# Hybrid image network: conditional convolution, selective scan, Fourier mixing, quantised feed-forward

A Trainium2 kernel in Tile, and a series of changes to it. Each change is traced through the code, then its result is given.

The kernel handles images in pairs, in two phases joined by the DRAM tensor `mid`. In `phase_one`, `layer0` runs a routed convolution block whose nine `outs` come from `gp`, a pool of 14 slots; `prepare`, `run_scans` and `finish` then do normalisation, four-direction scans, output norm and MLP. `alternate` interleaves, section by section at each `yield`, `finish` of one pair with `layer0` of the next. In `phase_two`, two layers of Fourier mixing by DFT matmuls and a float8 feed-forward are applied. Semaphores are generated from tracked tile accesses, a slot is released after its tile's last access, and the Activation engine keeps code order in `phase_one`.

## The inputs

The reference program's inputs, by name, type and shape:

~~~text
x: float32 [64, 96, 28, 28]
L0_conv_r_w1: float32 [24, 96]
L0_conv_r_b1: float32 [24]
L0_conv_r_w2: float32 [4, 24]
L0_conv_r_b2: float32 [4]
L0_conv_exp_w: float32 [576, 96]
L0_conv_bn1_g: float32 [576]
L0_conv_bn1_b: float32 [576]
L0_conv_bn1_m: float32 [576]
L0_conv_bn1_v: float32 [576]
L0_conv_dw_w: float32 [4, 576, 5, 5]
L0_conv_bn2_g: float32 [576]
L0_conv_bn2_b: float32 [576]
L0_conv_bn2_m: float32 [576]
L0_conv_bn2_v: float32 [576]
L0_conv_se_w1: float32 [24, 576]
L0_conv_se_b1: float32 [24]
L0_conv_se_w2: float32 [576, 24]
L0_conv_se_b2: float32 [576]
L0_conv_pw_w: float32 [4, 96, 576]
L0_conv_bn3_g: float32 [96]
L0_conv_bn3_b: float32 [96]
L0_conv_bn3_m: float32 [96]
L0_conv_bn3_v: float32 [96]
L1_conv_norm1_g: float32 [96]
L1_conv_norm1_b: float32 [96]
L1_conv_in_proj_w: float32 [384, 96]
L1_conv_in_proj_b: float32 [384]
L1_conv_conv_w: float32 [192, 1, 3, 3]
L1_conv_conv_b: float32 [192]
L1_conv_x_proj_w: float32 [4, 38, 192]
L1_conv_dt_projs_w: float32 [4, 192, 6]
L1_conv_dt_projs_b: float32 [4, 192]
L1_conv_A_logs: float32 [4, 192, 16]
L1_conv_Ds: float32 [4, 192]
L1_conv_out_norm_g: float32 [192]
L1_conv_out_norm_b: float32 [192]
L1_conv_out_proj_w: float32 [96, 192]
L1_conv_out_proj_b: float32 [96]
L1_conv_norm2_g: float32 [96]
L1_conv_norm2_b: float32 [96]
L1_conv_mlp_w1: float32 [384, 96]
L1_conv_mlp_b1: float32 [384]
L1_conv_mlp_w2: float32 [96, 384]
L1_conv_mlp_b2: float32 [96]
L2_attn_w1: float32 [192, 96]
L2_attn_bn1_gamma: float32 [192]
L2_attn_bn1_beta: float32 [192]
L2_attn_bn1_mean: float32 [192]
L2_attn_bn1_var: float32 [192]
L2_attn_r: float32 [192, 192]
L2_attn_i: float32 [192, 192]
L2_attn_rb: float32 [192]
L2_attn_ib: float32 [192]
L2_attn_w2: float32 [96, 192]
L2_attn_bn2_gamma: float32 [96]
L2_attn_bn2_beta: float32 [96]
L2_attn_bn2_mean: float32 [96]
L2_attn_bn2_var: float32 [96]
L2_ffn_W1: float32 [384, 96]
L2_ffn_b1: float32 [384]
L2_ffn_W2: float32 [96, 384]
L2_ffn_b2: float32 [96]
L3_attn_w1: float32 [192, 96]
L3_attn_bn1_gamma: float32 [192]
L3_attn_bn1_beta: float32 [192]
L3_attn_bn1_mean: float32 [192]
L3_attn_bn1_var: float32 [192]
L3_attn_r: float32 [192, 192]
L3_attn_i: float32 [192, 192]
L3_attn_rb: float32 [192]
L3_attn_ib: float32 [192]
L3_attn_w2: float32 [96, 192]
L3_attn_bn2_gamma: float32 [96]
L3_attn_bn2_beta: float32 [96]
L3_attn_bn2_mean: float32 [96]
L3_attn_bn2_var: float32 [96]
L3_ffn_W1: float32 [384, 96]
L3_ffn_b1: float32 [384]
L3_ffn_W2: float32 [96, 384]
L3_ffn_b2: float32 [96]
~~~

## The kernel

This version passes the check below.

~~~python
from contextlib import ExitStack
import numpy as np
import concourse.bass as bass
import concourse.tile as tile
from concourse import mybir
from concourse._compat import with_exitstack
F32 = mybir.dt.float32
BF16 = mybir.dt.bfloat16
F16 = mybir.dt.float16
F8 = mybir.dt.float8e5
AF = mybir.ActivationFunctionType
ALU = mybir.AluOpType
AX = mybir.AxisListType
ET = mybir.EngineType
PSUM = bass.MemoryType.PSUM
C = 96
HW = 28
L = HW * HW
HALF = L // 2
DI = 192
NS = 16
KB = 99
NKC = 4
NJ = 7
TJ = 112
EXP_LN = "natural_log_exp_and_others"
SPANS = ((0, 512), (512, L))
class Act:
    def __init__(self, nc):
        self.nc = nc
        self.current = None
    def __call__(self, out, in_, func, **kw):
        if func in (AF.Exp, AF.Ln):
            if self.current != EXP_LN:
                self.nc.scalar.preload_act_table_set(EXP_LN)
            self.current = EXP_LN
        elif func in (AF.Silu, AF.Gelu):
            self.current = func
        elif func is AF.Sqrt:
            self.current = func
        self.nc.scalar.activation(out, in_, func, **kw)
def halves(t):
    return t.rearrange("p (a b) -> p a b", a=2)
def image(t):
    return t.rearrange("p (h w) -> p h w", w=HW)
def inverse_root(nc, act, r, v, sums, scale):
    nc.vector.tensor_scalar(halves(v), sums, scale, 1e-5, ALU.mult, ALU.add)
    act(r, v, AF.Ln)
    act(r, r, AF.Exp, scale=-0.5)
    nc.gpsimd.tensor_mul(v, v, r)
    nc.vector.scalar_tensor_tensor(v, v, -0.5, r, ALU.mult, ALU.mult)
    nc.vector.scalar_tensor_tensor(r, v, 1.5, r, ALU.add, ALU.mult)
def batch_norm(nc, act, pool, par, p, n, eps, name):
    s = pool.tile([p, n], F32, name=f"{name}_s")
    b = pool.tile([p, n], F32, name=f"{name}_b")
    act(s, par[:, 3, :], AF.Sqrt, bias=eps[:p])
    nc.vector.reciprocal(s, s)
    nc.vector.tensor_mul(s, s, par[:, 0, :])
    nc.vector.tensor_mul(b, par[:, 2, :], s)
    nc.vector.tensor_sub(b, par[:, 1, :], b)
    return s, b
def phase_one(ctx, tc, act, a, mid, npairs):
    nc = tc.nc
    cst = ctx.enter_context(tc.tile_pool(name="cst", bufs=1))
    resp = ctx.enter_context(tc.tile_pool(name="resp", bufs=2))
    gp = ctx.enter_context(tc.tile_pool(name="gp", bufs=14))
    s1 = ctx.enter_context(tc.tile_pool(name="s1", bufs=1))
    s2 = ctx.enter_context(tc.tile_pool(name="s2", bufs=2))
    s3 = ctx.enter_context(tc.tile_pool(name="s3", bufs=3))
    pb2 = ctx.enter_context(tc.tile_pool(name="pb2", bufs=2, space=PSUM))
    pb1 = ctx.enter_context(tc.tile_pool(name="pb1", bufs=2, space=PSUM))
    py = ctx.enter_context(tc.tile_pool(name="py", bufs=1, space=PSUM))
    def load(name, dtype=F32):
        src = a[name]
        t = cst.tile(list(src.shape), dtype, name=f"c_{name}")
        nc.sync.dma_start(t, src)
        return t
    def const(p, value, name):
        t = cst.tile([p, 1], F32, name=name)
        nc.vector.memset(t, value)
        return t
    eps3 = const(128, 1e-3, "eps3")
    eps5 = const(128, 1e-5, "eps5")
    one = const(128, 1.0, "one")
    ident = load("ident")
    sel = load("sel", BF16)
    ones = cst.tile([128, 128], F32, name="ones")
    nc.vector.memset(ones, 1.0)
    row_b, col_b = [], []
    for b in range(2):
        t = cst.tile([128, 128], F32, name=f"row_b{b}")
        nc.vector.memset(t, 0.0)
        nc.vector.memset(t[64 * b : 64 * b + 64, :], 1.0)
        row_b.append(t)
        t = cst.tile([128, 128], F32, name=f"col_b{b}")
        nc.vector.memset(t, 0.0)
        nc.vector.memset(t[:, 64 * b : 64 * b + 64], 1.0)
        col_b.append(t)
    block = cst.tile([128, 128], F32, name="block")
    nc.vector.memset(block, 0.0)
    for b in range(2):
        nc.vector.memset(block[64 * b : 64 * b + 64, 64 * b : 64 * b + 64], 1.0)
    r_w1, r_b1, r_w2 = load("r_w1"), load("r_b1"), load("r_w2")
    r_b2 = cst.tile([128, 4], F32, name="r_b2")
    nc.sync.dma_start(r_b2, a["r_b2"].partition_broadcast(128))
    exp_w, dw_w, pw_w = load("exp_w"), load("dw_w"), load("pw_w")
    bn1_s, bn1_b = batch_norm(nc, act, cst, load("bn1"), 128, 5, eps3, "bn1")
    bn2_s, bn2_b = batch_norm(nc, act, cst, load("bn2"), 128, 5, eps3, "bn2")
    bn3_s, bn3_b = batch_norm(nc, act, cst, load("bn3"), C, 1, eps3, "bn3")
    se_w1, se_b1, se_w2, se_b2 = load("se_w1"), load("se_b1"), load("se_w2"), load("se_b2")
    pads = []
    for i in range(3):
        t = cst.tile([128, HW + 4, HW + 4], F32, name=f"pad{i}")
        nc.gpsimd.memset(t, 0.0)
        pads.append(t)
    mean_s = cst.tile([128, 2], F32, name="mean_s")
    nc.vector.memset(mean_s, 0.0)
    wp_s = cst.tile([128, 2, C], F32, name="wp_s")
    nc.vector.memset(wp_s, 0.0)
    vecs = load("vecs1")
    n1_g, n1_b, op_b, n2_g, n2_b, m_b2 = (vecs[:, i : i + 1] for i in range(6))
    in_w, in_b = load("in_w"), load("in_b")
    cv_w, cv_b = load("cv_w"), load("cv_b")
    xp_w, dt_w = load("xp_w"), load("dt_w")
    A = load("A_logs")
    act(A, A, AF.Exp)
    nc.vector.tensor_scalar_mul(A, A, -1.0)
    D4, Ds = load("Ds"), cst.tile([128, 2], F32, name="Ds_sum")
    nc.vector.reduce_sum(Ds, D4, axis=AX.X)
    on = load("on")
    op_w = load("op_w")
    m_w1, m_b1, m_w2 = load("m_w1"), load("m_b1"), load("m_w2")
    pad3 = []
    for i in range(2):
        t = cst.tile([128, HW + 2, HW + 2], F32, name=f"pad3_{i}")
        nc.gpsimd.memset(t, 0.0)
        pad3.append(t)
    dts = cst.tile([128, L], F32, name="dts")
    nc.gpsimd.memset(dts, 1.0)
    def layer0(p):
        x = resp.tile([C, 2, L], F32, name="x")
        nc.sync.dma_start(x, a["x"][2 * p : 2 * p + 2].rearrange("b c n -> c b n"))
        pool = s1.tile([C, 2], F32, name="pool")
        nc.vector.reduce_sum(pool, x, axis=AX.X)
        ph = pb1.tile([128, 512], F32, name="b1")
        nc.tensor.matmul(ph[:24, :2], r_w1, pool, start=True, stop=True)
        hdn = s1.tile([24, 2], F32, name="hdn")
        act(hdn, ph[:24, :2], AF.Relu, bias=r_b1, scale=1.0 / L)
        hb = s1.tile([24, 2, 128], F32, name="hb")
        nc.vector.tensor_copy(hb, hdn[:, :, None].broadcast_to([24, 2, 128]))
        pl = pb1.tile([128, 512], F32, name="b1")
        for b in range(2):
            nc.tensor.matmul(pl[:, 4 * b : 4 * b + 4], hb[:, b, :], r_w2, start=True, stop=True)
        rw = s1.tile([128, 2, 4], F32, name="rw")
        nc.vector.tensor_add(
            rw, pl[:, :8].rearrange("p (b e) -> p b e", b=2), r_b2[:, None, :].broadcast_to([128, 2, 4])
        )
        red = s1.tile([128, 2], F32, name="red")
        nc.vector.reduce_max(red, rw, axis=AX.X)
        nc.vector.tensor_sub(rw, rw, red[:, :, None].broadcast_to([128, 2, 4]))
        act(rw, rw, AF.Exp)
        nc.vector.reduce_sum(red, rw, axis=AX.X)
        nc.vector.reciprocal(red, red)
        nc.vector.tensor_mul(rw, rw, red[:, :, None].broadcast_to([128, 2, 4]))
        rws = s1.tile([128, 4], F32, name="rws")
        for b in range(2):
            nc.vector.tensor_copy(rws[64 * b : 64 * b + 64, :], rw[64 * b : 64 * b + 64, b, :])
        def mix(out, of, weights):
            for e in range(4):
                if e == 0:
                    nc.vector.tensor_scalar_mul(out, of(e), weights(e))
                else:
                    nc.vector.scalar_tensor_tensor(out, of(e), weights(e), out, ALU.mult, ALU.add)
        kb = s1.tile([128, 9, 25], F32, name="kb")
        wp = s1.tile([128, 8, C], F32, name="wp")
        for b in range(2):
            w = lambda e, b=b: rw[:, b, e : e + 1]
            mix(kb[:, 4 * b : 4 * b + 4, :], lambda e: dw_w[:, e, 0:4, :], w)
            mix(wp[:, 4 * b : 4 * b + 4, :], lambda e: pw_w[:, e, 0:4, :], w)
        mix(kb[:, 8, :], lambda e: dw_w[:, e, 4, :], lambda e: rws[:, e : e + 1])
        for b in range(2):
            r = slice(64 * b, 64 * b + 64)
            mix(wp_s[r, b, :], lambda e, r=r: pw_w[r, e, 4, :], lambda e, r=r: rws[r, e : e + 1])
        yield
        sums = s1.tile([128, 9], F32, name="sums")
        outs = [None] * 9
        for n, i in enumerate([8, 0, 1, 2, 3, 4, 5, 6, 7]):
            c = 4 if i == 8 else i % 4
            pe = pb2.tile([128, 1024], F32, name="b2")
            for lo, hi in SPANS:
                if i == 8:
                    for b in range(2):
                        nc.tensor.matmul(
                            pe[64 * b : 64 * b + 64, lo:hi], exp_w[:, 512:576], x[:, b, lo:hi],
                            start=True, stop=True,
                        )
                else:
                    nc.tensor.matmul(
                        pe[:, lo:hi], exp_w[:, 128 * c : 128 * c + 128], x[:, i // 4, lo:hi],
                        start=True, stop=True,
                    )
            pad = pads[n % len(pads)]
            act(
                pad[:, 2 : 2 + HW, 2 : 2 + HW], image(pe[:, :L]), AF.Silu,
                scale=bn1_s[:, c : c + 1], bias=bn1_b[:, c : c + 1],
            )
            o = gp.tile([128, L], F32, name="g")
            outs[i] = o
            if i in VECTOR_TILES:
                for t in range(25):
                    view = pad[:, t // 5 : t // 5 + HW, t % 5 : t % 5 + HW]
                    tap = kb[:, i, t : t + 1]
                    if t == 0:
                        nc.vector.tensor_scalar_mul(image(o), view, tap)
                    else:
                        nc.vector.scalar_tensor_tensor(image(o), view, tap, image(o), ALU.mult, ALU.add)
                src = o
                dst = o
            else:
                pc = pb2.tile([128, 2, 512], F32, name="b2")
                for dy in range(5):
                    dg = s3.tile([128, 5, 128], F32, name="dg")
                    nc.gpsimd.tensor_mul(
                        dg,
                        ident[:, None, :].broadcast_to([128, 5, 128]),
                        kb[:, i, 5 * dy : 5 * dy + 5, None].broadcast_to([128, 5, 128]),
                    )
                    for h in range(2):
                        for dx in range(5):
                            nc.tensor.matmul(
                                pc[:, h, :HALF].rearrange("p (h w) -> p h w", w=HW),
                                dg[:, dx, :],
                                pad[:, 14 * h + dy : 14 * h + dy + 14, dx : dx + HW],
                                start=(dy == 0 and dx == 0),
                                stop=(dy == 4 and dx == 4),
                            )
                src, dst = pc[:, :, :HALF], halves(o)
            act(
                dst, src, AF.Silu, scale=bn2_s[:, c : c + 1], bias=bn2_b[:, c : c + 1],
                accum_out=sums[:, i : i + 1],
            )
            yield
        for b in range(2):
            r = slice(64 * b, 64 * b + 64)
            nc.vector.tensor_copy(mean_s[r, b : b + 1], sums[r, 8:9])
        pz = pb1.tile([128, 512], F32, name="b1")
        for b in range(2):
            for c in range(5):
                rhs = mean_s[:, b : b + 1] if c == 4 else sums[:, 4 * b + c : 4 * b + c + 1]
                nc.tensor.matmul(pz[:24, b : b + 1], se_w1[:, c, :], rhs, start=(c == 0), stop=(c == 4))
        z = s1.tile([24, 2], F32, name="z")
        act(z, pz[:24, :2], AF.Silu, bias=se_b1, scale=1.0 / L)
        pg = pb1.tile([128, 512], F32, name="b1")
        for c in range(5):
            nc.tensor.matmul(pg[:, 2 * c : 2 * c + 2], se_w2[:, c, :], z, start=True, stop=True)
        gate = s1.tile([128, 5, 2], F32, name="gate")
        nc.vector.tensor_add(
            gate, pg[:, :10].rearrange("p (c b) -> p c b", b=2), se_b2[:, :, None].broadcast_to([128, 5, 2])
        )
        act(gate, gate, AF.Exp, scale=-1.0)
        nc.vector.tensor_scalar_add(gate, gate, 1.0)
        nc.vector.reciprocal(gate, gate)
        for b in range(2):
            v = wp[:, 4 * b : 4 * b + 4, :]
            nc.vector.tensor_mul(v, v, gate[:, 0:4, b : b + 1].broadcast_to([128, 4, C]))
            r = slice(64 * b, 64 * b + 64)
            nc.vector.tensor_scalar_mul(wp_s[r, b, :], wp_s[r, b, :], gate[r, 4, b : b + 1])
        for b in range(2):
            for h in range(2):
                cols = slice(HALF * h, HALF * h + HALF)
                pp = pb1.tile([128, 512], F32, name="b1")
                for c in range(5):
                    w = wp_s[:, b, :] if c == 4 else wp[:, 4 * b + c, :]
                    o = outs[8] if c == 4 else outs[4 * b + c]
                    nc.tensor.matmul(pp[:C, :HALF], w, o[:, cols], start=(c == 0), stop=(c == 4))
                y = s2.tile([C, HALF], F32, name="y0")
                act(y, pp[:C, :HALF], AF.Identity, scale=bn3_s, bias=bn3_b)
                nc.gpsimd.tensor_add(x[:, b, cols], x[:, b, cols], y)
        yield x
    def norm(src, out, gain, shift):
        pm = pb2.tile([128, 2, 512], F32, name="b2")
        for h in range(2):
            nc.tensor.matmul(pm[:C, h, :HALF], ones[:C, :C], src[:, HALF * h : HALF * h + HALF], start=True, stop=True)
        nc.vector.scalar_tensor_tensor(halves(out), pm[:C, :, :HALF], -1.0 / C, halves(src), ALU.mult, ALU.add)
        sq = s1.tile([128, L], F32, name="sq")
        act(sq[:C], out, AF.Square)
        pv = pb2.tile([128, 2, 512], F32, name="b2")
        for h in range(2):
            nc.tensor.matmul(pv[:C, h, :HALF], ones[:C, :C], sq[:C, HALF * h : HALF * h + HALF], start=True, stop=True)
        r = s1.tile([128, L], F32, name="r")
        inverse_root(nc, act, r[:C], sq[:C], pv[:C, :, :HALF], 1.0 / C)
        nc.vector.tensor_mul(out, out, r[:C])
        nc.vector.tensor_scalar(out, out, gain, shift, ALU.mult, ALU.add)
    def kind(T):
        return T // 2
    def in_proj(xn, T, z):
        base = DI if z else 0
        pt = pb2.tile([128, 1024], F32, name="b2")
        for lo, hi in SPANS:
            if T < 2:
                nc.tensor.matmul(pt[:, lo:hi], in_w[:, base : base + 128], xn[:, T, lo:hi], start=True, stop=True)
            else:
                for b in range(2):
                    nc.tensor.matmul(
                        pt[64 * b : 64 * b + 64, lo:hi], in_w[:, base + 128 : base + DI], xn[:, b, lo:hi],
                        start=True, stop=True,
                    )
        return pt
    def prepare(x):
        xn = s1.tile([C, 2, L], F32, name="xn")
        for b in range(2):
            norm(x[:, b, :], xn[:, b, :], n1_g, n1_b)
        xi, zs = [], []
        for T in range(3):
            t = kind(T)
            pt = in_proj(xn, T, False)
            pad = pad3[T % 2]
            act(pad[:, 1 : 1 + HW, 1 : 1 + HW], image(pt[:, :L]), AF.Identity, bias=in_b[:, t : t + 1])
            o = gp.tile([128, L], F32, name="g")
            for k in range(9):
                view = pad[:, k // 3 : k // 3 + HW, k % 3 : k % 3 + HW]
                tap = cv_w[:, t, k : k + 1]
                if k == 0:
                    nc.vector.tensor_scalar(image(o), view, tap, cv_b[:, t : t + 1], ALU.mult, ALU.add)
                else:
                    nc.vector.scalar_tensor_tensor(image(o), view, tap, image(o), ALU.mult, ALU.add)
            xi.append(o)
        for T in range(3):
            pt = in_proj(xn, T, True)
            z = gp.tile([128, L], F32, name="g")
            act(z, pt[:, :L], AF.Silu, bias=in_b[:, 2 + kind(T) : 3 + kind(T)])
            zs.append(z)
        for T in range(3):
            act(xi[T], xi[T], AF.Silu)
        return xi, zs
    def split(pt, name):
        t = s2.tile([C, L], BF16, name=name)
        rest = s1.tile([128, L], F32, name="sq")
        act(t, pt[:C, :L], AF.Copy)
        nc.vector.tensor_sub(rest[:64], pt[:64, :L], t[:64])
        nc.gpsimd.tensor_copy(t[:64], rest[:64])
        nc.gpsimd.tensor_sub(t[:32], rest[:32], t[:32])
        return t
    def project(k, src):
        parts = []
        for lo_col, n in ((0, 108), (108, 96)):
            pt = pb2.tile([128, 1024], F32, name="b2")
            for lo, hi in SPANS:
                for T in range(3):
                    nc.tensor.matmul(
                        pt[:n, lo:hi], xp_w[:, T, k, lo_col : lo_col + n], src[T][:, lo:hi],
                        start=(T == 0), stop=(T == 2),
                    )
            if n == 108:
                nc.vector.tensor_copy(dts[32 * k : 32 * k + 12, :], pt[96:108, :L])
            parts.append(split(pt, "bs" if n == 108 else "cs"))
        return parts
    def steps(k, T, src):
        pt = pb2.tile([128, 1024], F32, name="b2")
        for lo, hi in SPANS:
            nc.tensor.matmul(
                pt[:, lo:hi], dt_w[32 * k : 32 * k + 13, T, :], dts[32 * k : 32 * k + 13, lo:hi],
                start=True, stop=True,
            )
        e = s1.tile([128, L], F32, name="r")
        dt = s2.tile([128, L], F32, name="dt")
        u = s2.tile([128, L], F32, name="u")
        act(e, pt[:, :L], AF.Abs)
        act(e, e, AF.Exp, scale=-1.0)
        act(dt, e, AF.Ln, bias=one)
        nc.vector.tensor_scalar(u, e, 1.0, -1.0, ALU.add, ALU.add)
        nc.gpsimd.tensor_sub(e, e, u)
        nc.vector.scalar_tensor_tensor(dt, pt[:, :L], 0.0, dt, ALU.max, ALU.add)
        nc.gpsimd.tensor_add(dt, dt, e)
        nc.gpsimd.tensor_mul(u, dt, src[T])
        return dt, u
    def scan(k, T, dt, u, bs, cs, ysum):
        yp = py.tile([128, 1024], F32, name="yp")
        for n in range(NS):
            da = s3.tile([128, L], F32, name="da")
            act(da, dt, AF.Exp, scale=A[:, kind(T), k, n : n + 1])
            pbv = pb2.tile([128, 1024], F32, name="b2")
            for lo, hi in SPANS:
                nc.tensor.matmul(pbv[:, lo:hi], sel[:, T, n, :], bs[:, lo:hi], start=True, stop=True)
            db = s2.tile([128, L], F32, name="db")
            nc.vector.tensor_mul(db, pbv[:, :L], u)
            h = s3.tile([128, L], F32, name="h")
            if k < 2:
                nc.vector.tensor_tensor_scan(h, da, db, 0.0, ALU.mult, ALU.add)
            else:
                nc.vector.tensor_tensor_scan(h[:, ::-1], da[:, ::-1], db[:, ::-1], 0.0, ALU.mult, ALU.add)
            pcv = pb2.tile([128, 1024], F32, name="b2")
            for lo, hi in SPANS:
                nc.tensor.matmul(pcv[:, lo:hi], sel[:, T, n, :], cs[:, lo:hi], start=True, stop=True)
            if n % 2 == 0:
                cv = s2.tile([128, L], F32, name="cv")
                act(cv, pcv[:, :L], AF.Copy)
                nc.gpsimd.tensor_mul(h, h, cv)
            else:
                nc.vector.tensor_mul(h, pcv[:, :L], h)
            for lo, hi in SPANS:
                nc.tensor.matmul(yp[:, lo:hi], ident, h[:, lo:hi], start=(n == 0), stop=(n == NS - 1))
            yield
        if k % 2 == 0:
            nc.vector.tensor_add(ysum, yp[:, :L], ysum)
        else:
            v = yp[:, :L].rearrange("p (w h) -> p h w", h=HW)
            nc.vector.tensor_add(image(ysum), v, image(ysum))
    def run_scans(xi):
        ysum = []
        for T in range(3):
            y = gp.tile([128, L], F32, name="g")
            nc.vector.tensor_scalar_mul(y, xi[T], Ds[:, kind(T) : kind(T) + 1])
            ysum.append(y)
        todo = [(k, T) for k in (0, 2, 1, 3) for T in range(3)]
        src = xi
        ready = {0: project(0, src)}
        inputs = {(0, 0): steps(0, 0, src)}
        for at, (k, T) in enumerate(todo):
            if k == 2 and T == 0:
                xt = []
                for t in range(3):
                    v = gp.tile([128, L], F32, name="g")
                    nc.gpsimd.tensor_copy(
                        v.rearrange("p (w h) -> p w h", h=HW), xi[t].rearrange("p (h w) -> p w h", w=HW)
                    )
                    xt.append(v)
            bs, cs = ready[k]
            units = scan(k, T, *inputs.pop((k, T)), bs, cs, ysum[T])
            for n, _ in enumerate(units):
                if at + 1 < len(todo):
                    nk, nT = todo[at + 1]
                    if n == 4 and nk != k:
                        ready[nk] = project(nk, xi if nk % 2 == 0 else xt)
                    if n == 8:
                        inputs[nk, nT] = steps(nk, nT, xi if nk % 2 == 0 else xt)
        return ysum, xt
    def finish(p, x, ysum, zs, xc, sq):
        def sums(tiles, T):
            pt = pb2.tile([128, 2, 512], F32, name="b2")
            terms = (
                [(ones, tiles[T]), (row_b[T], tiles[2])]
                if T < 2
                else [(col_b[0], tiles[0]), (col_b[1], tiles[1]), (block, tiles[2])]
            )
            for h in range(2):
                for n, (w, t) in enumerate(terms):
                    nc.tensor.matmul(
                        pt[:, h, :HALF], w, t[:, HALF * h : HALF * h + HALF],
                        start=(n == 0), stop=(n == len(terms) - 1),
                    )
            return pt[:, :, :HALF]
        for T in range(3):
            m = sums(ysum, T)
            nc.vector.scalar_tensor_tensor(halves(xc[T]), m, -1.0 / DI, halves(ysum[T]), ALU.mult, ALU.add)
            act(sq[T], xc[T], AF.Square)
        yield
        for T in range(3):
            v = sums(sq, T)
            r = s1.tile([128, L], F32, name="r")
            inverse_root(nc, act, r, s1.tile([128, L], F32, name="sq"), v, 1.0 / DI)
            nc.vector.tensor_mul(xc[T], xc[T], r)
            t = kind(T)
            nc.vector.tensor_scalar(xc[T], xc[T], on[:, 0, t : t + 1], on[:, 1, t : t + 1], ALU.mult, ALU.add)
            nc.gpsimd.tensor_mul(xc[T], xc[T], zs[T])
        yield
        for b in range(2):
            for h in range(2):
                cols = slice(HALF * h, HALF * h + HALF)
                po = pb1.tile([128, 512], F32, name="b1")
                nc.tensor.matmul(po[:C, :HALF], op_w[:, 0, :], xc[b][:, cols], start=True, stop=False)
                nc.tensor.matmul(po[:C, :HALF], op_w[:, 1 + b, :], xc[2][:, cols], start=False, stop=True)
                nc.vector.scalar_tensor_tensor(x[:, b, cols], po[:C, :HALF], op_b, x[:, b, cols], ALU.add, ALU.add)
        xn = s1.tile([C, 2, L], F32, name="xn")
        for b in range(2):
            norm(x[:, b, :], xn[:, b, :], n2_g, n2_b)
        yield
        for b in range(2):
            for h in range(2):
                cols = slice(HALF * h, HALF * h + HALF)
                hid = s1.tile([128, 3, HALF], F32, name="hid")
                for m in range(3):
                    pm = pb1.tile([128, 512], F32, name="b1")
                    nc.tensor.matmul(pm[:, :HALF], m_w1[:, 128 * m : 128 * m + 128], xn[:, b, cols], start=True, stop=True)
                    act(hid[:, m, :], pm[:, :HALF], AF.Gelu, bias=m_b1[:, m : m + 1])
                po = pb1.tile([128, 512], F32, name="b1")
                for m in range(3):
                    nc.tensor.matmul(po[:C, :HALF], m_w2[:, m, :], hid[:, m, :], start=(m == 0), stop=(m == 2))
                nc.vector.scalar_tensor_tensor(x[:, b, cols], po[:C, :HALF], m_b2, x[:, b, cols], ALU.add, ALU.add)
            yield
        nc.sync.dma_start(mid[2 * p : 2 * p + 2].rearrange("b c n -> c b n"), x)
    def alternate(first, second):
        last = None
        streams = [first, second]
        while streams:
            for s in list(streams):
                try:
                    got = next(s)
                    if s is second:
                        last = got
                except StopIteration:
                    streams.remove(s)
        return last
    x = alternate(iter(()), layer0(0))
    for p in range(npairs):
        xi, zs = prepare(x)
        ysum, xt = run_scans(xi)
        ahead = layer0(p + 1) if p + 1 < npairs else iter(())
        x = alternate(finish(p, x, ysum, zs, xi, xt), ahead)
VECTOR_TILES = (8, 2, 5)
def phase_two(ctx, tc, a, mid, out, npairs):
    nc = tc.nc
    cst = ctx.enter_context(tc.tile_pool(name="cst2", bufs=1))
    tp = ctx.enter_context(tc.tile_pool(name="tp", bufs=3))
    q2 = ctx.enter_context(tc.tile_pool(name="q2", bufs=2))
    q1 = ctx.enter_context(tc.tile_pool(name="q1", bufs=1))
    pb2 = ctx.enter_context(tc.tile_pool(name="pb2b", bufs=2, space=PSUM))
    pb1 = ctx.enter_context(tc.tile_pool(name="pb1b", bufs=4, space=PSUM))
    act = Act(nc)
    eps5 = cst.tile([128, 1], F32, name="eps5b")
    nc.vector.memset(eps5, 1e-5)
    ones = cst.tile([C, C], F32, name="ones2")
    nc.vector.memset(ones, 1.0)
    def load(name, dtype=F32):
        t = cst.tile(list(a[name].shape), dtype, name=f"d_{name}")
        nc.sync.dma_start(t, a[name])
        return t
    def rows(name, p):
        n, m = a[name].shape
        t = cst.tile([p, n, m], F32, name=f"d_{name}")
        nc.sync.dma_start(t, a[name].rearrange("n m -> (n m)").partition_broadcast(p).rearrange("p (n m) -> p n m", n=n))
        return t
    layers = []
    for i in (2, 3):
        n = f"l{i}_"
        w = {}
        s, b = batch_norm(nc, act, cst, rows(n + "bn1", C + 1), C + 1, DI, eps5, n + "bn1")
        w1 = cst.tile([C + 1, DI], F32, name=n + "w1")
        nc.sync.dma_start(w1[:C], a[n + "w1"])
        nc.vector.tensor_mul(w1[:C], w1[:C], s[:C])
        nc.vector.tensor_copy(w1[C : C + 1], b[C : C + 1])
        s, _ = batch_norm(nc, act, cst, rows(n + "bn2", C), C, C, eps5, n + "bn2")
        w2 = load(n + "w2")
        nc.vector.tensor_mul(w2, w2, s[:, None, :].broadcast_to([C, 2, C]))
        _, b2 = batch_norm(nc, act, cst, load(n + "bn2c"), C, 1, eps5, n + "bn2c")
        w["w1"], w["w2"], w["b2"] = w1, w2, b2
        w["mix"] = rows(n + "mix", KB)
        for name in ("W1", "W2"):
            t = load(n + name)
            q = cst.tile(list(t.shape), F8, name=f"{n}{name}q")
            nc.vector.tensor_copy(q, t, saturate=False)
            w[name] = q
        for name in ("c1", "c2"):
            t = load(n + name)
            q = cst.tile(list(t.shape), F8, name=f"{n}{name}q")
            nc.vector.tensor_copy(q, t, saturate=False)
            nc.vector.tensor_copy(t, q)
            w[name] = t
        layers.append(w)
    fwd, inv = load("fwd"), load("inv")
    xns = []
    for i in range(2):
        t = cst.tile([C + 1, 2, L], F32, name=f"xn2_{i}")
        nc.vector.memset(t[C : C + 1], 1.0)
        xns.append(t)
    nc.scalar.preload_act_table_set(EXP_LN)
    def norm(src, out, **kw):
        pm = pb2.tile([C, 2, 512], F32, name="b2")
        for h in range(2):
            nc.tensor.matmul(pm[:, h, :HALF], ones, src[:, HALF * h : HALF * h + HALF], start=True, stop=True)
        xc = q2.tile([C, L], F32, name="xc")
        nc.vector.scalar_tensor_tensor(halves(xc), pm[:, :, :HALF], -1.0 / C, halves(src), ALU.mult, ALU.add)
        sq = q1.tile([C, L], F32, name="sq2")
        nc.scalar.activation(sq, xc, AF.Square)
        pv = pb2.tile([C, 2, 512], F32, name="b2")
        for h in range(2):
            nc.tensor.matmul(pv[:, h, :HALF], ones, sq[:, HALF * h : HALF * h + HALF], start=True, stop=True)
        r = q1.tile([C, L], F32, name="r2")
        inverse_root(nc, nc.scalar.activation, r, sq, pv[:, :, :HALF], 1.0 / C)
        nc.vector.tensor_mul(out, xc, r, **kw)
    def attention(t, w, xn):
        for b in range(2):
            norm(t[:, b, :], xn[:C, b, :])
        ht = q2.tile([TJ, NJ, 2 * DI], F32, name="ht")
        for j in range(NJ):
            ph = pb1.tile([128, 512], F32, name="b1")
            for b in range(2):
                nc.tensor.matmul(
                    ph[:TJ, DI * b : DI * b + DI], xn[:, b, TJ * j : TJ * j + TJ], w["w1"], start=True, stop=True
                )
            nc.scalar.activation(ht[:, j, :], ph[:TJ, : 2 * DI], AF.Relu)
        rd, di, rb, ib = (w["mix"][:, i : i + 1, :].broadcast_to([KB, 2, DI]) for i in range(4))
        z = q2.tile([KB, 2 * NKC, 2 * DI], F32, name="zf")
        for c in range(NKC):
            xs = []
            for part in range(2):
                px = pb1.tile([128, 512], F32, name="b1")
                for j in range(NJ):
                    nc.tensor.matmul(
                        px[:KB, : 2 * DI], fwd[:, j, part * NKC + c, :], ht[:, j, :],
                        start=(j == 0), stop=(j == NJ - 1),
                    )
                s = q2.tile([KB, 2, DI], F32, name=f"x{part}")
                nc.scalar.copy(s, px[:KB, : 2 * DI].rearrange("p (b d) -> p b d", b=2))
                xs.append(s)
            xr, xi = xs
            p1 = q2.tile([KB, 2, DI], F32, name="p1")
            p2 = q2.tile([KB, 2, DI], F32, name="p2")
            p3 = q2.tile([KB, 2, DI], F32, name="p3")
            p4 = q2.tile([KB, 2, DI], F32, name="p4")
            zr = z[:, c, :].rearrange("p (b d) -> p b d", b=2)
            zi = z[:, NKC + c, :].rearrange("p (b d) -> p b d", b=2)
            nc.vector.tensor_mul(p1, xr, rd)
            nc.vector.tensor_add(p1, p1, rb)
            nc.gpsimd.tensor_mul(p2, xi, di)
            nc.gpsimd.tensor_mul(p3, xr, di)
            nc.gpsimd.tensor_add(p3, p3, ib)
            nc.vector.tensor_mul(p4, xi, rd)
            nc.vector.tensor_sub(xr, p1, p2)
            nc.scalar.activation(xr, xr, AF.Relu)
            nc.gpsimd.tensor_add(p1, p1, p2)
            nc.vector.scalar_tensor_tensor(zr, p1, 0.0, xr, ALU.max, ALU.add)
            nc.vector.tensor_sub(xi, p3, p4)
            nc.scalar.activation(xi, xi, AF.Relu)
            nc.gpsimd.tensor_add(p3, p3, p4)
            nc.vector.scalar_tensor_tensor(zi, p3, 0.0, xi, ALU.max, ALU.subtract)
        y = q1.tile([C, 2, 2, L], F32, name="yf")
        for b in range(2):
            for half in range(2):
                for h in range(2):
                    pi = pb1.tile([128, 512], F32, name="b1")
                    for c in range(2 * NKC):
                        nc.tensor.matmul(
                            pi[:C, :HALF],
                            z[:, c, DI * b + C * half : DI * b + C * half + C],
                            inv[:, c, HALF * h : HALF * h + HALF],
                            start=(c == 0), stop=(c == 2 * NKC - 1),
                        )
                    dst = y[:, b, half, HALF * h : HALF * h + HALF]
                    if h == 0:
                        nc.scalar.copy(dst, pi[:C, :HALF])
                    else:
                        nc.vector.tensor_copy(dst, pi[:C, :HALF])
        for b in range(2):
            for h in range(2):
                cols = slice(HALF * h, HALF * h + HALF)
                po = pb1.tile([128, 512], F32, name="b1")
                for half in range(2):
                    nc.tensor.matmul(
                        po[:C, :HALF], w["w2"][:, half, :], y[:, b, half, cols], start=(half == 0), stop=(half == 1)
                    )
                nc.vector.scalar_tensor_tensor(
                    t[:, b, cols], po[:C, :HALF], w["b2"], t[:, b, cols], ALU.add, ALU.add
                )
    def feed_forward(t, w):
        for b in range(2):
            xq = q2.tile([C, L], F8, name="xq")
            norm(t[:, b, :], xq, saturate=False)
            for h in range(2):
                cols = slice(HALF * h, HALF * h + HALF)
                h16 = q2.tile([128, 3, HALF], F16, name="h16")
                hq = q2.tile([128, 3, HALF], F8, name="hq")
                for m in range(3):
                    ph = pb1.tile([128, 512], F32, name="b1")
                    nc.tensor.matmul(
                        ph[:, :HALF], w["W1"][:, 128 * m : 128 * m + 128], xq[:, cols], start=True, stop=True
                    )
                    nc.scalar.copy(h16[:, m, :], ph[:, :HALF])
                    nc.vector.tensor_scalar(
                        h16[:, m, :], h16[:, m, :], w["c1"][:, m : m + 1], 0.0, ALU.add, ALU.max
                    )
                nc.vector.tensor_copy(hq, h16, saturate=False)
                po = pb1.tile([128, 512], F32, name="b1")
                for m in range(3):
                    nc.tensor.matmul(po[:C, :HALF], w["W2"][:, m, :], hq[:, m, :], start=(m == 0), stop=(m == 2))
                y16 = q2.tile([C, HALF], F16, name="y16")
                nc.scalar.copy(y16, po[:C, :HALF])
                nc.vector.tensor_scalar(y16, y16, w["c2"], None, ALU.add)
                nc.gpsimd.tensor_add(t[:, b, cols], t[:, b, cols], y16)
    for p in range(npairs):
        t = tp.tile([C, 2, L], F32, name="t")
        nc.sync.dma_start(t, mid[2 * p : 2 * p + 2].rearrange("b c n -> c b n"))
        for i, w in enumerate(layers):
            attention(t, w, xns[(2 * p + i) % 2])
            feed_forward(t, w)
        nc.sync.dma_start(out[2 * p : 2 * p + 2].rearrange("b c n -> c b n"), t)
def hybrid_kernel(tc, a, out, only=None):
    npairs = a["x"].shape[0] // 2
    with ExitStack() as ctx:
        dram = ctx.enter_context(tc.tile_pool(name="mid", bufs=1, space=bass.MemoryType.DRAM))
        mid = dram.tile([2 * npairs, C, L], F32, name="mid")
        if only == 1:
            mid = out
        if only == 2:
            mid = a["x"]
        if only != 2:
            with ExitStack() as one, tc.manual_schedule(engines={ET.Activation}):
                phase_one(one, tc, Act(tc.nc), a, mid, npairs)
        if only != 1:
            with ExitStack() as two:
                phase_two(two, tc, a, mid, out, npairs)
def _stack(v, axis=0):
    v = np.moveaxis(np.asarray(v), axis, 0)
    n = v.shape[0] // 128
    parts = [v[128 * i : 128 * i + 128] for i in range(n)]
    rest = v[128 * n :]
    parts.append(np.concatenate([rest, rest], 0))
    return np.ascontiguousarray(np.stack(parts, 1))
def _arrays(i):
    f = lambda v: np.ascontiguousarray(np.asarray(v))
    g = lambda n: np.asarray(i["L0_conv_" + n])
    o = {}
    x = np.asarray(i["x"])
    o["x"] = x.reshape(x.shape[0], C, L)
    o["r_w1"], o["r_b1"] = f(g("r_w1").T), f(g("r_b1")[:, None])
    o["r_w2"], o["r_b2"] = f(g("r_w2").T), f(g("r_b2"))
    o["exp_w"] = f(g("exp_w").T)
    for n in ("bn1", "bn2"):
        o[n] = f(np.stack([_stack(g(f"{n}_{c}")) for c in "gbmv"], 1))
    o["bn3"] = f(np.stack([g(f"bn3_{c}")[:, None] for c in "gbmv"], 1))
    o["dw_w"] = f(np.moveaxis(_stack(g("dw_w").reshape(4, 576, 25), 1), 2, 1))
    o["pw_w"] = f(np.moveaxis(_stack(g("pw_w"), 2), 2, 1))
    o["se_w1"], o["se_b1"] = _stack(g("se_w1").T), f(g("se_b1")[:, None])
    o["se_w2"], o["se_b2"] = f(np.moveaxis(_stack(g("se_w2")), 2, 0).transpose(0, 2, 1)), _stack(g("se_b2"))
    g = lambda n: np.asarray(i["L1_conv_" + n])
    names = ("norm1_g", "norm1_b", "out_proj_b", "norm2_g", "norm2_b", "mlp_b2")
    o["vecs1"] = f(np.stack([g(n) for n in names], 1))
    o["in_w"] = f(g("in_proj_w").T)
    b = g("in_proj_b")
    o["in_b"] = f(np.concatenate([_stack(b[:DI]), _stack(b[DI:])], 1))
    o["cv_w"], o["cv_b"] = _stack(g("conv_w").reshape(DI, 9)), _stack(g("conv_b"))
    xw = g("x_proj_w")
    xp = np.zeros((128, 3, 4, 204), xw.dtype)
    dw, db = g("dt_projs_w"), g("dt_projs_b")
    dt = np.zeros((128, 3, 128), dw.dtype)
    for b in range(2):
        for k in range(4):
            for rows, T, d in ((slice(0, 128), b, slice(0, 128)), (slice(64 * b, 64 * b + 64), 2, slice(128, DI))):
                xp[rows, T, k, 96 + 6 * b : 102 + 6 * b] = xw[k, :6, d].T
                for s in range(3):
                    at = 32 * s + 16 * b
                    xp[rows, T, k, at : at + 16] = xw[k, 6:22, d].T
                    xp[rows, T, k, 108 + at : 124 + at] = xw[k, 22:38, d].T
                dt[32 * k + 6 * b : 32 * k + 6 * b + 6, T, rows] = dw[k, d].T
                dt[32 * k + 12, T, rows] = db[k, d]
    o["xp_w"], o["dt_w"] = xp, dt
    o["A_logs"] = _stack(g("A_logs"), 1)
    o["Ds"] = _stack(g("Ds"), 1)
    o["on"] = f(np.stack([_stack(g("out_norm_g")), _stack(g("out_norm_b"))], 1))
    ow = g("out_proj_w").T
    op = np.zeros((128, 3, C), ow.dtype)
    op[:, 0] = ow[:128]
    op[:64, 1] = ow[128:]
    op[64:, 2] = ow[128:]
    o["op_w"] = op
    o["m_w1"], o["m_b1"] = f(g("mlp_w1").T), f(g("mlp_b1").reshape(3, 128).T)
    o["m_w2"] = f(g("mlp_w2").T.reshape(3, 128, C).transpose(1, 0, 2))
    for j in (2, 3):
        g = lambda n: np.asarray(i[f"L{j}_attn_" + n])
        n = f"l{j}_"
        stats = ("gamma", "beta", "mean", "var")
        o[n + "w1"] = f(g("w1").T)
        o[n + "bn1"] = f(np.stack([g("bn1_" + s) for s in stats]))
        o[n + "bn2"] = f(np.stack([g("bn2_" + s) for s in stats]))
        o[n + "bn2c"] = f(np.stack([g("bn2_" + s)[:, None] for s in stats], 1))
        o[n + "w2"] = f(g("w2").T.reshape(2, C, C).transpose(1, 0, 2))
        o[n + "mix"] = f(np.stack([np.diagonal(g("r")), np.diagonal(g("i")), g("rb"), g("ib")]))
        g = lambda n: np.asarray(i[f"L{j}_ffn_" + n])
        o[n + "W1"], o[n + "c1"] = f(g("W1").T), f(g("b1").reshape(3, 128).T)
        o[n + "W2"], o[n + "c2"] = f(g("W2").T.reshape(3, 128, C).transpose(1, 0, 2)), f(g("b2")[:, None])
    import ml_dtypes
    o["ident"] = np.eye(128, dtype=np.float32)
    sel = np.zeros((3, 2, NS, 3, NS, 128), np.float32)
    for n in range(NS):
        for b in range(2):
            sel[:, b, n, b, n, :] = 1
            sel[:, b, n, 2, n, 64 * b : 64 * b + 64] = 1
    o["sel"] = sel.reshape(96, 3, NS, 128).astype(ml_dtypes.bfloat16)
    bins, points = np.arange(KB * NKC), np.arange(L)
    kept = bins <= L // 2
    angle = 2 * np.pi * ((bins[:, None] * points[None, :]) % L) / L
    cos = np.where(kept[:, None], np.cos(angle), 0.0) / HW
    sin = np.where(kept[:, None], np.sin(angle), 0.0) / HW
    once = np.where((bins == 0) | (bins == L // 2), 0.5, 1.0)
    fw = np.stack([cos, -sin]).reshape(2 * NKC, KB, NJ, TJ)
    o["fwd"] = f(fw.transpose(3, 2, 0, 1).astype(np.float32))
    iv = np.stack([once[:, None] * cos, -sin]).reshape(2 * NKC, KB, L)
    o["inv"] = f(iv.transpose(1, 0, 2).astype(np.float32))
    return o
def kernel(**inputs):
    import concourse.bacc as bacc
    from concourse.bass_utils import run_bass_kernel_spmd
    arrays = {f"in_{n}": v for n, v in _arrays(inputs).items()}
    nc = bacc.Bacc("TRN2", target_bir_lowering=False, num_devices=1)
    a = {
        n[3:]: nc.dram_tensor(n, v.shape, mybir.dt.from_np(v.dtype), kind="ExternalInput").ap()
        for n, v in arrays.items()
    }
    nb = arrays["in_x"].shape[0]
    out = nc.dram_tensor("out", (nb, C, L), F32, kind="ExternalOutput").ap()
    with tile.TileContext(nc) as tc:
        hybrid_kernel(tc, a, out)
    r = run_bass_kernel_spmd(nc, [arrays], core_ids=[0])
    return r.results[0]["out"].reshape(nb, C, HW, HW)
~~~

## The check

Each version is built for the chip and then run in the instruction-level simulator with its race detector on. The run must end, and the outputs must be finite and agree with the reference within bounds. A version can fail by a data race (a PSUM bank conflict among them), a semaphore race, a deadlock, NaN or inf, wrong values, a read of memory that it has not written, or a refusal by the build. The simulator fills memory that was never written with NaN and refuses most reads of bytes that still belong to an earlier tile. Tile gives a tile its slot at its first write; tiles of one tag take their slots in the order in which the code first writes them, while other ready work may be reordered; a deadlock over slots is found when the kernel is built.

## Change 1, to the kernel above

~~~diff
--- before.py
+++ after.py
@@ -450,15 +450,21 @@
                         start=(n == 0), stop=(n == len(terms) - 1),
                     )
             return pt[:, :, :HALF]
+        xc, sq = [], []
         for T in range(3):
             m = sums(ysum, T)
-            nc.vector.scalar_tensor_tensor(halves(xc[T]), m, -1.0 / DI, halves(ysum[T]), ALU.mult, ALU.add)
-            act(sq[T], xc[T], AF.Square)
+            c = gp.tile([128, L], F32, name="g")
+            nc.vector.scalar_tensor_tensor(halves(c), m, -1.0 / DI, halves(ysum[T]), ALU.mult, ALU.add)
+            q = gp.tile([128, L], F32, name="g")
+            act(q, c, AF.Square)
+            xc.append(c)
+            sq.append(q)
         yield
         for T in range(3):
             v = sums(sq, T)
             r = s1.tile([128, L], F32, name="r")
-            inverse_root(nc, act, r, s1.tile([128, L], F32, name="sq"), v, 1.0 / DI)
+            act(halves(r), v, AF.Ln, scale=1.0 / DI, bias=eps5)
+            act(r, r, AF.Exp, scale=-0.5)
             nc.vector.tensor_mul(xc[T], xc[T], r)
             t = kind(T)
             nc.vector.tensor_scalar(xc[T], xc[T], on[:, 0, t : t + 1], on[:, 1, t : t + 1], ALU.mult, ALU.add)
~~~

The change makes `finish` write its centred tiles and squares to six new `gp` tiles instead of those passed as `xc` and `sq`, and replaces its `inverse_root` call with an `AF.Ln` and an `AF.Exp`. Two things are to be checked: whether the 14 `gp` slots cover these tiles beside `ysum`, `zs` and `layer0`'s `outs`, and whether `r` stays accurate enough for the output bounds.

In code order `gp` serves three `xi`, three `zs`, three `ysum` and three `xt`: 12 of `bufs=14`. `xc, sq = [], []` rebinds the parameters, so the passed `xi` and `xt` are last read in `run_scans`, and their six slots free without any event in `finish`. The six new tiles beside `ysum` and `zs` again make 12. `ysum` is last read in the first section of `finish`, `sq` and `zs` in the second, and `alternate` runs both before `layer0` writes `outs[8]`. Three `xc` and nine `outs` make 12, so every first write finds a slot.

`act(halves(r), v, AF.Ln, scale=1.0 / DI, bias=eps5)` forms the same variance plus 1e-5, and `AF.Exp` with `scale=-0.5` takes its inverse root; the Newton step goes. The Trainium skill (ScalarE: Activation LUTs) gives exp at most 187 ULP over [-10,10], some 2.2e-5 relative. `scan` already carries an unrefined `AF.Exp` in `da` through 784 recurrence steps, and `steps` takes `dt` from an `AF.Ln` with no Newton step, so one such factor on `xc` stays inside the same bounds.

Verdict: it passes the check.

Result: the version passed the check.

## Change 2, to the kernel above

~~~diff
--- before.py
+++ after.py
@@ -458,7 +458,7 @@
         for T in range(3):
             v = sums(sq, T)
             r = s1.tile([128, L], F32, name="r")
-            inverse_root(nc, act, r, s1.tile([128, L], F32, name="sq"), v, 1.0 / DI)
+            inverse_root(nc, act, r, sq[T], v, 1.0 / DI)
             nc.vector.tensor_mul(xc[T], xc[T], r)
             t = kind(T)
             nc.vector.tensor_scalar(xc[T], xc[T], on[:, 0, t : t + 1], on[:, 1, t : t + 1], ALU.mult, ALU.add)
~~~

The change passes `sq[T]`, in place of a new `s1` tile named `sq`, as the scratch tile of `inverse_root` in the second loop of `finish`. Two things are to be checked: whether every matmul that `sums(sq, T)` issues in any pass reads squares, and whether the `gp` slots behind `sq` stay held through these writes while `layer0` first writes its `outs`.

`sums(sq, 0)` reads `sq[0]` and `sq[2]`; `sums(sq, 1)` reads `sq[1]` and `sq[2]`; `sums(sq, 2)` reads all three, through `col_b[0]`, `col_b[1]` and `block`. `inverse_root` writes its scratch `v` three times: variance plus 1e-5, that times `r`, then times -0.5 and `r`. As `r` is the inverse root, `v` ends at -0.5. Passes 0 and 1 thus leave `sq[0]` and `sq[1]` at -0.5 everywhere, and the tracked dependency orders those writes before the matmuls of pass 2.

Each output of pass 2 then receives 128 × -0.5 = -64 instead of 128 squares, plus 64 true squares from `sq[2]`. Scaled by 1/192, this is negative wherever the 64 squares sum below 64. `act(r, v, AF.Ln)` reads it from `sq[2]` and returns NaN.

At the second place, `xi`, `zs`, `ysum` and `xt` hold 12 of 14 slots. `sq` stays held through pass 2, and `layer0` writes `outs[8]` after that section, so slots are sound.

Verdict: it produces NaN or inf.

Result: the version produced NaN or inf.

~~~text
NonfiniteError: dt.float32@g_1829_set:[[784, 128], [1, 784]]_acted has 100352 nan elements, 100%
~~~

## Change 3, on top of change 1

~~~diff
--- before.py
+++ after.py
@@ -434,8 +434,8 @@
                         ready[nk] = project(nk, xi if nk % 2 == 0 else xt)
                     if n == 8:
                         inputs[nk, nT] = steps(nk, nT, xi if nk % 2 == 0 else xt)
-        return ysum, xt
-    def finish(p, x, ysum, zs, xc, sq):
+        return ysum
+    def finish(p, x, ysum, zs):
         def sums(tiles, T):
             pt = pb2.tile([128, 2, 512], F32, name="b2")
             terms = (
@@ -463,8 +463,7 @@
         for T in range(3):
             v = sums(sq, T)
             r = s1.tile([128, L], F32, name="r")
-            act(halves(r), v, AF.Ln, scale=1.0 / DI, bias=eps5)
-            act(r, r, AF.Exp, scale=-0.5)
+            inverse_root(nc, act, r, s1.tile([128, L], F32, name="sq"), v, 1.0 / DI)
             nc.vector.tensor_mul(xc[T], xc[T], r)
             t = kind(T)
             nc.vector.tensor_scalar(xc[T], xc[T], on[:, 0, t : t + 1], on[:, 1, t : t + 1], ALU.mult, ALU.add)
@@ -510,9 +509,9 @@
     x = alternate(iter(()), layer0(0))
     for p in range(npairs):
         xi, zs = prepare(x)
-        ysum, xt = run_scans(xi)
+        ysum = run_scans(xi)
         ahead = layer0(p + 1) if p + 1 < npairs else iter(())
-        x = alternate(finish(p, x, ysum, zs, xi, xt), ahead)
+        x = alternate(finish(p, x, ysum, zs), ahead)
 VECTOR_TILES = (8, 2, 5)
 def phase_two(ctx, tc, a, mid, out, npairs):
     nc = tc.nc
~~~

The change stops returning `xt` from `run_scans` and passing `xi` and `xt` to `finish`, and computes `r` there with `inverse_root` and an `s1` scratch tile named `sq`. Two things are to be checked: whether the single `s1` slot of `sq` is released by each earlier user before `inverse_root` writes it, and whether the `gp` slots of `xi` and `xt` free in time for the tiles of `finish`.

`s1` has `bufs=1`, so every tile named `sq` shares one slot. The user before `finish` is `rest` in `split`, last called from `project(3, xt)` and last read by `nc.gpsimd.tensor_sub(t[:32], rest[:32], t[:32])`, which waits on nothing in `finish`. Each pass's scratch is last read inside `inverse_root`, by the `scalar_tensor_tensor` that adds 1.5, so the next pass can take the slot. Within `finish`, `norm` asks for it only in the third section, and `layer0` has no tile of that name. The `gp` list `sq` is left alone, so `sums(sq, 2)` still reads squares in all three tiles.

`xi` is last read for direction 2 and `xt` by `steps(3, 2, xt)`, both in `run_scans`; `finish` receives neither. Their six slots free independently, and `zs`, `ysum`, `xc` and `sq` hold 12 of 14. After the second section only three `xc` are live, and the nine `outs` bring the count to 12. No first write waits on a later access.

Verdict: it passes the check.

Result: the version passed the check.

## Change 4, on top of change 3

~~~diff
--- before.py
+++ after.py
@@ -463,7 +463,7 @@
         for T in range(3):
             v = sums(sq, T)
             r = s1.tile([128, L], F32, name="r")
-            inverse_root(nc, act, r, s1.tile([128, L], F32, name="sq"), v, 1.0 / DI)
+            inverse_root(nc, act, r, sq[T], v, 1.0 / DI)
             nc.vector.tensor_mul(xc[T], xc[T], r)
             t = kind(T)
             nc.vector.tensor_scalar(xc[T], xc[T], on[:, 0, t : t + 1], on[:, 1, t : t + 1], ALU.mult, ALU.add)
~~~

The change gives `inverse_root` in `finish` the `gp` tile `sq[T]` as its scratch operand, in place of a new `s1` tile. Two things are to be checked: whether the `gp` slots of `sq` are released in time for the `outs` that `layer0` writes, and whether each `sq[T]` has had its last read by `sums` before `inverse_root` overwrites it.

`finish` writes `c` and `q` alternately, three each, beside three `ysum` and three `zs`: 12 of the 14 `gp` slots. `inverse_root` adds accesses to `sq[T]` only inside the second section, and `alternate` runs that section before `layer0` writes `outs[8]`. By then `ysum`, `zs` and `sq` have had their last accesses, leaving three `xc` and room for nine `outs`. The slots hold.

`sums` takes its other term list for `T = 2`: `col_b[0]` with `tiles[0]`, `col_b[1]` with `tiles[1]`, `block` with `tiles[2]`. So `sq[0]` and `sq[1]` are read again after passes 0 and 1 have used them as `v`. There `v` ends as -0.5 × (variance plus 1e-5) × `r` × `r`, which is -0.5 in every element.

Pass 2 sums 128 of these, -64, into each output, plus the 64 squares of `block`. Times 1/192, the value is negative wherever those squares sum below 64. It lands in `sq[2]`, and `act(r, v, AF.Ln)` takes the logarithm of a negative number: NaN.

Verdict: it produces NaN or inf.

Result: the version produced NaN or inf.

~~~text
NonfiniteError: dt.float32@g_4346_set:[[784, 128], [1, 784]]_acted has 100352 nan elements, 100%
~~~
